# A change to a kernel

A Trainium2 kernel in raw Bass. Each change is traced through the code before it is run; then its result is given, and at the end why.

## The inputs

From the reference program:

~~~python
kernel_name = 'mk_prb_d1_jaxref_r8_d067e6'
~~~

The reference program's inputs, by name, type and shape:

~~~text
L0_attn_x: float32 [2, 1024, 256]
L0_attn_Wq: float32 [256, 2048]
L0_attn_bq: float32 [2048]
L0_attn_Wk: float32 [256, 2048]
L0_attn_bk: float32 [2048]
L0_attn_Wv: float32 [256, 2048]
L0_attn_bv: float32 [2048]
L0_attn_Wo: float32 [2048, 256]
L0_attn_bo: float32 [256]
L0_ffn_gate_W_packed: int32 [2048, 128]
L0_ffn_gate_scales: float32 [2048, 8]
L0_ffn_up_W_packed: int32 [2048, 128]
L0_ffn_up_scales: float32 [2048, 8]
L0_ffn_down_W_packed: int32 [256, 1024]
L0_ffn_down_scales: float32 [256, 64]
~~~

## The kernel

This version passes the check below. Parts that the changes do not touch are left out, as marked.

~~~python
from contextlib import ExitStack
import numpy as np
import concourse.bass as bass
from concourse import mybir
F32, F32R = mybir.dt.float32, mybir.dt.float32r
BF16, I32, F8 = mybir.dt.bfloat16, mybir.dt.int32, mybir.dt.float8e4
ACT = mybir.ActivationFunctionType
ALU = mybir.AluOpType
AX = mybir.AxisListType
P = 128
BATCH, SEQ, DM = 2, 1024, 256
TOK = BATCH * SEQ
HEADS, DH = 16, 128
FF = 2048
QBLOCK = 32
KC = DM // P
NT = TOK // P
N = 512
EPS = 1e-5
SCALE = float(np.float32(1.0) / np.sqrt(np.float32(DH)))
GELU_A, GELU_B = 0.7978845608028654, 0.044715
LOADS = 4
MASKED = -3.0e38
def flat(ap):
    return ap.rearrange("p a b -> p (a b)")
# ... lines 26 to 34 left out
def attention(nc, sh, d, out):
    NH = BATCH * HEADS
    GROUP = N // (SEQ // HEADS)
# ... lines 38 to 40 left out
    QT = N // P
    QUARTER = 2 * P
    LAG = 3
    VSLOTS = 3
    NJ = FF // P
    TC = TOK // N
# ... lines 47 to 49 left out
    ps, ident = sh["ps"], sh["ident"]
    xn_hi, xn_lo = sh["xn_hi"], sh["xn_lo"]
    rows_acc = sh["acc"][:].rearrange("p a (t k) -> p (a t) k", k=DM)
    flat_acc = flat(sh["acc"][:])
    S = [ps[:, 0:2, :], ps[:, 2:4, :]]
    O, M = ps[:, 4, :], ps[:, 7, :]
    T = [ps[:, 5, :], ps[:, 6, :]]
    D = [ps[:, 4, :], ps[:, 5, :]]
    WT = flat(ps[:, 6:8, :])[:, 0:W6]
    with ExitStack() as c:
        sb = lambda name, shape, dt: c.enter_context(nc.sbuf_tensor(name, shape, dt))
        sem = lambda name: c.enter_context(nc.semaphore(name))
# ... lines 62 to 69 left out
        wq_hi, wq_lo = sb("wq_hi", [P, LOADS, KC, DH], F32R), sb("wq_lo", [P, LOADS, KC, DH], F32R)
# ... lines 71 to 74 left out
        with ExitStack() as early:
            eb = lambda name, shape, dt: early.enter_context(nc.sbuf_tensor(name, shape, dt))
# ... lines 77 to 80 left out
            scales = eb("scales", [P, NJ, W6 // QBLOCK], F32)
# ... lines 82 to 84 left out
            bo_col, bo_wide, bo_row = eb("bo_col", [P, KC], F32), eb("bo_wide", [P, KC, P], F32), eb("bo_row", [P, DM], F32)
# ... lines 86 to 93 left out
        x_in = [sem(f"x_in{q}") for q in range(5)]
        raw_in = [sem(f"raw_in{s}") for s in range(2)]
        first_scales_in, scales_in, bo_in, bq_in, kv_bias_in = (
            sem(s) for s in ("first_scales_in", "scales_in", "bo_in", "bq_in", "kv_bias_in"))
        first_scales_ready, scales_ready = sem("first_scales_ready"), sem("scales_ready")
        ident_zeroed, ident_made, ident_b_made, consts_set, bq_scaled_done = (
            sem(s) for s in ("ident_zeroed", "ident_made", "ident_b_made", "consts_set", "bq_scaled_done"))
        stats_done, mean_done, eps_done, rstd_done, rows_done = (
            sem(s) for s in ("stats_done", "mean_done", "eps_done", "rstd_done", "rows_done"))
        bo_wide_done, bo_t_done, bo_row_done, bo_added = (
            sem(s) for s in ("bo_wide_done", "bo_t_done", "bo_row_done", "bo_added"))
        xt_done, xt_hi_done, xt_lo_done = sem("xt_done"), sem("xt_hi_done"), sem("xt_lo_done")
        ints_done, codes_done, w_rows_done = sem("ints_done"), sem("codes_done"), sem("w_rows_done")
        wt_done, wt_hi_done, wt_lo_done = sem("wt_done"), sem("wt_hi_done"), sem("wt_lo_done")
        gu_done, sq_done, inner_done, th_done, gated_done, hid_done = (
            sem(s) for s in ("gu_done", "sq_done", "inner_done", "th_done", "gated_done", "hid_done"))
        hid_hi_done, hid_lo_done, down_done, acc_done = (
            sem(s) for s in ("hid_hi_done", "hid_lo_done", "down_done", "acc_done"))
# ... lines 112 to 115 left out
        wq_hi_done, wq_lo_done, qp_done, q_even_done, q_odd_done = (
            sem(s) for s in ("wq_hi_done", "wq_lo_done", "qp_done", "q_even_done", "q_odd_done"))
# ... lines 118 to 128 left out
        EARLY_AT = {1: "K1", 3: "O0b", 5: "O1a"}
        LATE_AT = {3: "Va"}
        AT = [FIRST_AT[0], EARLY_AT[1], FIRST_AT[2], EARLY_AT[3], LATE_AT[3], EARLY_AT[5], FIRST_AT[6], FIRST_AT[7]]
# ... lines 132 to 139 stand in the diff
            if name[0] == "K":
                return ("K", h + 1, int(name[1])) if h + 1 < NH else None
            if name[0] == "V":
# ... lines 143 to 146 left out
        ORDER += [job_of(h, name) for h in range(NH) for name in AT if job_of(h, name) is not None]
# ... lines 148 to 152 left out
        chunk_no = lambda s, ch: s // TILES * CHUNKS + chunk_of(s % TILES) + ch
# ... lines 154 to 157 left out
        TURNS = [("Q", 0, u) for u in range(8)] + [("F", k, 0) for k in range(STEPS)]
        for h in range(NH):
            for i in range(TILES):
                TURNS.append(("S", h, i))
                TURNS += [("Q", h // GROUP + 1, u) for u in q_steps(h, i)]
        place = {turn: k for k, turn in enumerate(TURNS)}
        bank_of = lambda *turn: S[place[turn] % 2]
        slot_of = lambda j: j % 4
        chunk_j = lambda k: k // (2 * TC) * 2 + k % 2
        half_no = lambda p, b: 2 * p + b + 1
        halves_at = lambda k: (((k - 3) // 2, 0) if k % 2 else ((k - 4) // 2, 1)) if k >= 3 else None
        def v_slots(pair):
            first, second = sorted((2 * pair % VSLOTS, (2 * pair + 1) % VSLOTS))
# ... lines 171 to 179 left out
        def _(sp):
            def load_x(tiles, arrived):
                sp.dma_start(rows_acc[:, tiles, :], x_tiles[:, tiles, :]).then_inc(arrived, 16)
            def load_raw(j):
                wait(sp, ints_done, j - 1)
                slot = j % 2
                dst = raw[:, slot, :]
                rows, cols = slice(j * P, (j + 1) * P), slice(j * P // 2, (j + 1) * P // 2)
                sp.dma_start(dst[:, 0:P], d["gate"][rows, :]).then_inc(raw_in[slot], 16)
                sp.dma_start(dst[:, P:2 * P], d["up"][rows, :]).then_inc(raw_in[slot], 16)
                sp.dma_start(dst[:, 2 * P:3 * P].rearrange("p (c k) -> p c k", c=2),
                             d["down"].rearrange("(c p) k -> p c k", p=P)[:, :, cols]).then_inc(raw_in[slot], 16)
            def load_scales(first, last, arrived, parts):
                for part in parts:
                    if part < 2:
                        dst, src = scales[:, first:last, 8 * part:8 * part + 8], d[("gate_scales", "up_scales")[part]]
                        src = src.rearrange("(j p) b -> p j b", p=P)[:, first:last, :]
                    else:
                        h = part - 2
                        dst = scales[:, first:last, 16 + 4 * h:20 + 4 * h]
                        src = d["down_scales"][h * P:(h + 1) * P, :].rearrange("p (j b) -> p j b", b=4)[:, first:last, :]
                    sp.dma_start(dst, src).then_inc(arrived, 16)
            def load_q_block(n):
                wait(sp, wq_lo_done, n - LOADS + 1)
                sp.dma_start(wq_in[:, n % LOADS, :, :], kv_cols("wq", n % HEADS * DH, DH)
                             ).then_inc(wq_loaded[n % LOADS], 16)
            def load_vw(pair):
                sp.wait_ge(kv_lo_done, pair + 1)
                for h in (2 * pair, 2 * pair + 1):
                    side = v_side(h)
                    sp.dma_start(kv_in[:, :, side * DH:(side + 1) * DH], kv_cols("wv", h % HEADS * DH, DH)
                                 ).then_inc(vw_loaded, 16)
            def load_wo(h):
                wait(sp, wo_lo_done, h)
                rows = slice(h % HEADS * DH, (h % HEADS + 1) * DH)
                sp.dma_start(wo_in[:], d["wo"][rows, :]).then_inc(wo_loaded, 16)
            def load_kw(pair):
                wait(sp, vw_lo_done, pair)
                sp.dma_start(kv_in[:], kv_cols("wk", pair * 2 * DH % (HEADS * DH), 2 * DH)).then_inc(kv_loaded, 16)
            def store(b):
                for half in range(2):
                    for ab in range(2):
                        g = b * (SEQ // P // 2) + 2 * half + ab
                        sp.wait_ge(job_lo_done, nth[("O", b * HEADS + HEADS - 1, half, ab)])
                        sp.dma_start(out.rearrange("(t p) k -> p t k", p=P)[:, 2 * g:2 * g + 2, :],
                                     rows_acc[:, 2 * g:2 * g + 2, :]).then_inc(out_stored, 16)
# ... lines 226 to 245 stand in the diff
            load_vw(0)
            load_kw(1)
            for h in range(NH):
                if h % 2 == 1 and (h + 3) // 2 < NH // 2:
                    load_kw((h + 3) // 2)
                if h == HEADS + 2:
# ... lines 252 to 256 left out
                if new_group(h):
                    o = h // GROUP + 1
                    for n in range(o * HEADS + LOADS, min((o + 1) * HEADS + LOADS, GROUPS * HEADS)):
                        load_q_block(n)
# ... lines 261 to 263 left out
        def _(act):
            def wq_high(n):
                act.wait_ge(wq_loaded[n % LOADS], 16 * (n // LOADS + 1))
                wait(act, qp_done, n - LOADS + 1)
                nc.scalar.activation(flat(wq_hi[:, n % LOADS, :, :]), flat(wq_in[:, n % LOADS, :, :]), ACT.Copy
                                     ).then_inc(wq_hi_done, 1)
            def q_evacuate(o, u):
# ... lines 271 to 273 left out
                act.wait_ge(qp_done, o * HEADS + n + 1)
                dst = q_all[:].rearrange("p m r c -> p (m r) c")[:, :, n:n + 1]
                nc.scalar.activation(dst.rearrange("p a b -> p (a b)"), bank_of("Q", o, u)[:, 1, :], ACT.Identity,
                                     bias=bq_scaled[:, n:n + 1], scale=SCALE).then_inc(q_odd_done, 1)
# ... lines 278 to 281 left out
            def xn_high(g):
                for b in (2 * g, 2 * g + 1):
                    act.wait_ge(xt_done, b + 1)
                    nc.scalar.activation(xn_hi[:, b % KC, g * N:(g + 1) * N], ps[:, xt_bank(b), :], ACT.Copy
                                         ).then_inc(xt_hi_done, 1)
            def weights_high(j):
                act.wait_ge(wt_done, j + 1)
                wait(act, down_done, 4 * (j // 2 - 1) * 2)
                nc.scalar.activation(w_hi[:, slot_of(j), :], WT, ACT.Copy).then_inc(wt_hi_done, 1)
            def hid_high(k):
                act.wait_ge(hid_done, k + 1)
                wait(act, down_done, half_no((k - 4) // 2 if k % 2 == 0 else (k - 5) // 2, 1))
                nc.scalar.activation(hid_hi[:, k % 4, :], act_buf[:, k % 4, :], ACT.Copy).then_inc(hid_hi_done, 1)
            def wo_high(h):
                act.wait_ge(wo_loaded, 16 * (h + 1))
                nc.scalar.activation(wo_hi[:, h % 2, :], wo_in[:], ACT.Copy).then_inc(wo_hi_done, 1)
            def vw_high(pair):
# ... lines 299 to 301 left out
                nc.scalar.activation(flat(vw_hi[:]), flat(kv_in[:]), ACT.Copy).then_inc(vw_hi_done, 1)
            def kw_high(pair):
# ... lines 304 to 306 left out
                nc.scalar.activation(flat(kv_hi[:]), flat(kv_in[:]), ACT.Copy).then_inc(kv_hi_done, 1)
# ... lines 308 to 318 left out
            def q_split(h, half):
# ... lines 320 to 322 left out
                rows = q_all[:, h % GROUP, half * 32:half * 32 + 32, :].rearrange("p r c -> p (r c)")
                nc.scalar.activation(q_hi[:, half, :], rows, ACT.Copy).then_inc(q_hi_done, 1)
            def pt_high(s):
                i = s % TILES
                for ch in range(banks_of(i)):
                    at = chunk_no(s, ch)
                    blocks = min(QT, i + 1 - ch * QT)
                    act.wait_ge(pt_done, at + 1)
                    first = pt_block(i // 2) + ch * QT
                    nc.scalar.activation(
                        pt_hi[:, first:first + blocks, i % 2 * P:(i % 2 + 1) * P],
                        T[at % 2][:, 0:blocks * P].rearrange("p (a b) -> p a b", b=P), ACT.Copy
                    ).then_inc(pt_hi_done, 1)
            def o_high(h, half):
                act.wait_ge(pv_done, 4 * h + 2 * half + 2)
                nc.scalar.activation(o_hi[:], O, ACT.Identity, bias=bv[:, h % HEADS:h % HEADS + 1]
                                     ).then_inc(o_hi_done, 1)
            def exps(s):
                act.wait_ge(max_done, s + 1)
                width = (s % TILES + 1) * P
                nc.scalar.activation(probs[:, s % 4, 0:width], probs[:, s % 4, 0:width], ACT.Exp,
                                     bias=neg_max[:, s % 16:s % 16 + 1], scale=-1.0,
                                     accum_out=row_sum[:, s % 16:s % 16 + 1]).then_inc(exp_done, 1)
            act.dma_start(rows_acc[:, 2:4, :], x_tiles[:, 2:4, :]).then_inc(x_in[1], 16)
            act.dma_start(wq_in[:, 1, :, :], kv_cols("wq", DH, DH)).then_inc(wq_loaded[1], 16)
            act.dma_start(bq[:], d["bq"]).then_inc(bq_in, 16)
            act.dma_start(rows_acc[:, 8:12, :], x_tiles[:, 8:12, :]).then_inc(x_in[3], 16)
            wq_high(0)
# ... lines 351 to 370 stand in the diff
            for k in range(STEPS):
                act.wait_ge(gu_done, k + 1)
                wait(act, hid_lo_done, k - 3)
                nc.scalar.activation(act_buf[:, k % 4, :], bank_of("F", k, 0)[:, 0, :], ACT.Square,
                                     scale=float(np.sqrt(GELU_B))).then_inc(sq_done, 1)
                if k > 0:
                    hid_high(k - 1)
# ... lines 378 to 385 stand in the diff
                    vw_high(0)
                evacuate(TAIL.get(k))
                if k == STEPS - 2:
                    act.wait_ge(wt_done, NJ)
# ... lines 390 to 392 left out
            for s in range(NH * TILES):
# ... lines 394 to 401 left out
                if i == 1:
                    act.wait_ge(scores_done, s)
                    q_split(h, 1)
                    if new_group(h):
                        wq_high((h + 1) // GROUP * HEADS)
                        wq_high((h + 1) // GROUP * HEADS + 1)
# ... lines 408 to 433 left out
        def _(pool):
# ... lines 435 to 437 left out
            def vw_low(pair):
                low(flat(vw_lo[:]), flat(kv_in[:]), flat(vw_hi[:]), vw_hi_done, pair + 1, vw_lo_done)
            def kw_low(pair):
                low(flat(kv_lo[:]), flat(kv_in[:]), flat(kv_hi[:]), kv_hi_done, pair + 1, kv_lo_done)
            def wq_low(n):
                slot = n % LOADS
                low(flat(wq_lo[:, slot, :, :]), flat(wq_in[:, slot, :, :]), flat(wq_hi[:, slot, :, :]), wq_hi_done, n + 1,
                    wq_lo_done)
            def q_low(h, half):
                rows = q_all[:, h % GROUP, half * 32:half * 32 + 32, :].rearrange("p r c -> p (r c)")
                low(q_lo[:, half, :], rows, q_hi[:, half, :], q_hi_done, 2 * h + half + 1, q_lo_done)
            def rstds(g):
                pool.wait_ge(eps_done, g + 1)
                tiles = slice(4 * g, 4 * g + 4)
                nc.gpsimd.tensor_tensor(rstd[:, tiles], var_eps[:, tiles], minus_half[:, tiles], ALU.pow
                                        ).then_inc(rstd_done, 1)
            def make_codes(j):
                pool.wait_ge(ints_done, j + 1)
                wait(pool, w_rows_done, j)
                nc.gpsimd.tensor_tensor(codes[:], mag[:], sgn[:], ALU.add).then_inc(codes_done, 1)
            def make_rows(j):
                pool.wait_ge(codes_done, j + 1)
                wait(pool, wt_done, j)
                if j == 0:
                    pool.wait_ge(first_scales_ready, 1)
                if j == 2:
                    pool.wait_ge(scales_ready, 1)
                values = codes[:].bitcast(F8).rearrange("p (b k four) -> p b k four", k=QBLOCK, four=4)[:, :, :, 0]
                scale = scales[:, j:j + 1, :].rearrange("p a b -> p b a").to_broadcast([P, W6 // QBLOCK, QBLOCK])
                nc.gpsimd.tensor_tensor(w_rows[:].rearrange("p (b k) -> p b k", k=QBLOCK), values, scale, ALU.mult
# ... lines 468 to 474 stand in the diff
            nc.gpsimd.memset(sh["ident_b"][:], 0.0).then_inc(sh["masks_zeroed"], 1)
            pool.wait_ge(sh["masks_zeroed"], 1)
            nc.gpsimd.affine_select(out=sh["ident_b"][:], in_=sh["ident_b"][:], compare_op=ALU.not_equal, fill=1.0, base=0,
                                    pattern=[[-1, P]], channel_multiplier=1).then_inc(ident_b_made, 1)
            nc.gpsimd.memset(ident[:], 0.0).then_inc(ident_zeroed, 1)
# ... lines 480 to 482 left out
            nc.gpsimd.affine_select(out=ident[:], in_=ident[:], compare_op=ALU.not_equal, fill=1.0, base=0,
                                    pattern=[[-1, P]], channel_multiplier=1).then_inc(ident_made, 1)
            nc.gpsimd.memset(mask_row[:], 0.0).then_inc(mask_zeroed, 1)
            pool.wait_ge(mask_zeroed, 1)
            nc.gpsimd.affine_select(out=mask_row[:, SEQ - P:SEQ], in_=mask_row[:, SEQ - P:SEQ], compare_op=ALU.is_ge,
# ... lines 488 to 523 stand in the diff
                    vw_low(0)
                if k == STEPS - 2:
                    pool.wait_ge(wt_done, NJ)
                    q_low(0, 0)
            for s in range(NH * TILES):
                h, i = divmod(s, TILES)
                at = slice(s % 16, s % 16 + 1)
# ... lines 531 to 534 left out
                nc.gpsimd.tensor_tensor(row, row, inv_sum[:, at].to_broadcast([P, (i + 1) * P]),
                                        ALU.mult).then_inc(probs_done, 1)
# ... lines 537 to 541 left out
                    low(wo_lo[:, h % 2, :], wo_in[:], wo_hi[:, h % 2, :], wo_hi_done, h + 1, wo_lo_done)
                if i == (6 if new_group(h) else 4) and h + 1 < NH:
                    q_low(h + 1, 0)
                if i == 5 and h % 2 == 0 and h // 2 + 1 < NH // 2:
# ... lines 546 to 558 stand in the diff
                nc.vector.tensor_scalar(var_eps[:, 4 * g:4 * g + 4], mean_var[:, 4 * g:4 * g + 4, 1], EPS, None,
                                        ALU.add).then_inc(eps_done, 1)
            def rows(g):
                dve.wait_ge(rstd_done, g + 1)
                wait(dve, xt_done, KC * (g - 1))
                for t in range(4 * g, 4 * g + 4):
                    nc.vector.tensor_scalar(xn_rows[:, g % 2, t % 4, :], rows_acc[:, t, :], mean_var[:, t, 0:1],
                                            rstd[:, t:t + 1], ALU.subtract, ALU.mult).then_inc(rows_done, 1)
            def xn_low(g):
                for b in (2 * g, 2 * g + 1):
                    ch = b % KC
                    dve.wait_ge(xt_hi_done, b + 1)
                    nc.vector.tensor_tensor(xn_lo[:, ch, g * N:(g + 1) * N], ps[:, xt_bank(b), :],
                                            xn_hi[:, ch, g * N:(g + 1) * N].bitcast(F32), ALU.subtract
                                            ).then_inc(xt_lo_done, 1)
            def integer(j, part):
                slot = j % 2
                if part == 0:
                    dve.wait_ge(raw_in[slot], j // 2 * 48 + 48)
                    wait(dve, codes_done, j)
                dst = mag if part < 2 else sgn
                pairs = dst[:].rearrange("p (k two) -> p k two", two=2)
                first, op0, second, op1 = (
                    (7, ALU.bitwise_and, 2, ALU.logical_shift_left), (2, ALU.logical_shift_right, 28, ALU.bitwise_and),
                    (8, ALU.bitwise_and, 4, ALU.logical_shift_left), (128, ALU.bitwise_and, None, None))[part]
                if second is None:
                    ins = nc.vector.tensor_scalar(pairs[:, :, part % 2], raw[:, slot, :], first, None, op0)
                else:
                    ins = nc.vector.tensor_scalar(pairs[:, :, part % 2], raw[:, slot, :], first, second, op0, op1)
                if part == 3:
                    ins.then_inc(ints_done, 1)
            def weights_low(j):
                dve.wait_ge(wt_hi_done, j + 1)
                nc.vector.tensor_tensor(w_lo[:, slot_of(j), :], WT, w_hi[:, slot_of(j), :].bitcast(F32), ALU.subtract
# ... lines 593 to 599 stand in the diff
                nc.vector.tensor_tensor(sums, D[b], sums, ALU.add).then_inc(acc_done, 1)
            def evacuate(job):
                if job is None:
                    return
                if job[0] == "K":
                    _, h, half = job
                    dve.wait_ge(job_hi_done, nth_hi[job])
                    cols = slice(half * N, (half + 1) * N)
                    ins = nc.vector.scalar_tensor_tensor(
                        k_lo[h % 2][:, cols], M, bk[:, h % HEADS:h % HEADS + 1],
                        k_hi[h % 2][:, cols].bitcast(F32), ALU.add, ALU.subtract)
# ... lines 611 to 614 left out
                else:
                    _, h, half, ab = job
                    dve.wait_ge(job_done, nth[job])
                    g = h // HEADS * (SEQ // P // 2) + 2 * half + ab
                    sums = flat_acc[:, g * PAIR:(g + 1) * PAIR]
                    ins = nc.vector.tensor_tensor(sums, M, sums, ALU.add)
                ins.then_inc(job_lo_done, 1)
            def wq_low(n):
                dve.wait_ge(wq_hi_done, n + 1)
                slot = n % LOADS
                nc.vector.tensor_tensor(
                    flat(wq_lo[:, slot, :, :]), flat(wq_in[:, slot, :, :]), flat(wq_hi[:, slot, :, :]).bitcast(F32),
                    ALU.subtract).then_inc(wq_lo_done, 1)
            def q_evacuate(o, u):
                n = 2 * u
                dve.wait_ge(qp_done, o * HEADS + n + 1)
                dst = q_all[:].rearrange("p m r c -> p (m r) c")[:, :, n:n + 1]
                nc.vector.tensor_scalar(dst.rearrange("p a b -> p (a b)"), bank_of("Q", o, u)[:, 0, :], bq[:, n:n + 1],
                                        SCALE, ALU.add, ALU.mult).then_inc(q_even_done, 1)
            def q_step(o, u):
                for n in (2 * u + 2, 2 * u + 3):
                    if n < HEADS:
                        wq_low(o * HEADS + n)
                if u == 0:
                    dve.wait_ge(q_lo_done, 2 * GROUP * o)
                q_evacuate(o, u)
            def pt_low(s, ch):
                i = s % TILES
                at = chunk_no(s, ch)
                blocks = min(QT, i + 1 - ch * QT)
                dve.wait_ge(pt_hi_done, at + 1)
                first = pt_block(i // 2) + ch * QT
                where = (slice(None), slice(first, first + blocks), slice(i % 2 * P, (i % 2 + 1) * P))
                nc.vector.tensor_tensor(pt_lo[where], T[at % 2][:, 0:blocks * P].rearrange("p (a b) -> p a b", b=P),
                                        pt_hi[where].bitcast(F32), ALU.subtract).then_inc(pt_lo_done, 1)
            def o_low(h, half):
# ... lines 651 to 690 stand in the diff
                nc.vector.scalar_tensor_tensor(at, at, 1.0, gate, ALU.add, ALU.mult).then_inc(inner_done, 1)
                if k and halves_at(k - 1):
                    add_down(*halves_at(k - 1))
                dve.wait_ge(th_done, k + 1)
# ... lines 695 to 702 stand in the diff
                    dve.wait_ge(kv_bias_in, 32)
                evacuate(TAIL.get(k))
            add_down(*halves_at(STEPS - 1))
# ... lines 706 to 710 left out
            for s in range(NH * TILES):
# ... lines 712 to 728 left out
                nc.vector.tensor_tensor_reduce(
                    probs[:, s % 4, 0:width], flat(bank_of("S", h, i))[:, 0:width], mask_row[:, SEQ - width:SEQ],
                    -1.0, -MASKED, ALU.add, ALU.min, neg_max[:, s % 16:s % 16 + 1]).then_inc(max_done, 1)
# ... lines 732 to 737 left out
                if i == 1 and new_group(h):
                    wq_low((h + 1) // GROUP * HEADS)
                    wq_low((h + 1) // GROUP * HEADS + 1)
                for u in q_steps(h, i):
                    q_step(h // GROUP + 1, u)
            def pt_lows(s):
                for ch in range(banks_of(s % TILES)):
                    pt_low(s, ch)
# ... lines 746 to 755 left out
        def _(pe):
# ... lines 757 to 765 left out
                    pe.wait_ge(q_even_done, a * GROUP + b + 1)
                    pe.wait_ge(q_odd_done, a * GROUP + b + 1)
            def idle(products):
# ... lines 769 to 782 stand in the diff
                for b in range(6):
                    last = nc.tensor.transpose(WT[:, b * P:(b + 1) * P], w_rows[:, b * P:(b + 1) * P], ident[:])
                last.then_inc(wt_done, 1)
            def gate_up(k):
                j, tc = chunk_j(k), k // 2 % TC
                bank_free("F", k, 0)
                if tc == 0:
                    pe.wait_ge(wt_lo_done, j + 1)
                if k < 2 * TC:
                    pe.wait_ge(xt_lo_done, KC * (tc + 1))
                cols = slice(tc * N, (tc + 1) * N)
                for n in range(2):
                    for ch in range(KC):
                        part = slice((2 * n + ch) * P, (2 * n + ch + 1) * P)
                        last = split_matmul(nc, bank_of("F", k, 0)[:, n, :], w_hi[:, slot_of(j), part],
                                            w_lo[:, slot_of(j), part], xn_hi[:, ch, cols], xn_lo[:, ch, cols],
                                            ch == 0, ch == KC - 1)
# ... lines 800 to 805 stand in the diff
                    cols = slice((2 * b + t) * P, (2 * b + t + 1) * P)
                    for k in (2 * p, 2 * p + 1):
                        slot = slot_of(chunk_j(k))
                        last = split_matmul(nc, D[b][:, t * DM:(t + 1) * DM], hid_hi[:, k % 4, cols], hid_lo[:, k % 4, cols],
                                            w_hi[:, slot, 4 * P:W6], w_lo[:, slot, 4 * P:W6], k == 2 * p, k == 2 * p + 1)
                last.then_inc(down_done, 1)
            def project_k(h, half):
                pe.wait_ge(kv_lo_done, h // 2 + 1)
                first = h // HEADS * SEQ + half * N
                part, cols = slice(h % 2 * DH, (h % 2 + 1) * DH), slice(first, first + N)
                for ch in range(KC):
                    last = split_matmul(nc, M, kv_hi[:, ch, part], kv_lo[:, ch, part], xn_hi[:, ch, cols],
                                        xn_lo[:, ch, cols], ch == 0, ch == KC - 1)
                return last
            def project_v(pair, j):
                pe.wait_ge(vw_lo_done, pair + 1)
                for t in range(2):
                    first = pair * 2 // HEADS * SEQ + (2 * j + t) * P
                    part = slice(first, first + P)
                    for ch in range(KC):
                        last = split_matmul(nc, M[:, t * 2 * DH:(t + 1) * 2 * DH], xn_hi[:, ch, part],
                                            xn_lo[:, ch, part], vw_hi[:, ch, :], vw_lo[:, ch, :], ch == 0, ch == KC - 1)
                return last
            def output(h, half, ab):
                pe.wait_ge(wo_lo_done, h + 1)
                pe.wait_ge(o_lo_done, 2 * h + half + 1)
                for t in range(2):
                    cols = slice((2 * ab + t) * P, (2 * ab + t + 1) * P)
                    last = split_matmul(nc, M[:, t * DM:(t + 1) * DM], o_hi[:, cols], o_lo[:, cols], wo_hi[:, h % 2, :],
                                        wo_lo[:, h % 2, :], True, True)
                return last
            def run(job):
                if job is None:
                    return
                wait(pe, job_lo_done, nth[job] - 1)
                last = {"K": project_k, "V": project_v, "O": output}[job[0]](*job[1:])
                last.then_inc(job_done, 1)
            def q_step(o, u):
                bank_free("Q", o, u)
                cols = slice(o * N, (o + 1) * N)
                for v in range(2):
                    n = o * HEADS + 2 * u + v
                    pe.wait_ge(wq_lo_done, n + 1)
                    for ch in range(KC):
                        last = split_matmul(nc, bank_of("Q", o, u)[:, v, :], wq_hi[:, n % LOADS, ch, :],
# ... lines 851 to 856 stand in the diff
                if i == 0:
                    pe.wait_ge(job_lo_done, nth[("K", h, 1)])
                if i % QT == 0:
                    pe.wait_ge(q_lo_done, 2 * h + i // QT + 1)
                half, cols = i // QT, slice(i % QT * P, (i % QT + 1) * P)
                for bank in range(i // QT + 1):
                    width = min(N, (i + 1) * P - bank * N)
                    keys = slice(bank * N, bank * N + width)
                    last = split_matmul(nc, bank_of("S", h, i)[:, bank, 0:width], q_hi[:, half, cols], q_lo[:, half, cols],
                                        k_hi[h % 2][:, keys], k_lo[h % 2][:, keys], True, True)
                last.then_inc(scores_done, 1)
            def transposes(s):
                i = s % TILES
                pe.wait_ge(probs_done, s + 1)
                if s == 0:
                    pe.wait_ge(acc_done, STEPS)
                for ch in range(banks_of(i)):
                    at = chunk_no(s, ch)
                    wait(pe, pt_lo_done, at - 1)
                    for n in range(min(QT, i + 1 - ch * QT)):
                        b = ch * QT + n
                        last = nc.tensor.transpose(T[at % 2][:, n * P:(n + 1) * P], probs[:, s % 4, b * P:(b + 1) * P],
                                                   ident[:])
                    last.then_inc(pt_done, 1)
            def with_v(h, q):
# ... lines 882 to 885 left out
                for s in range(2 * q + 2):
                    first = P if s == 2 * q + 1 else 0
                    out_ = O[:, q % 2 * QUARTER + first:(q % 2 + 1) * QUARTER]
                    b = pt_block(q) + s
                    last = split_matmul(nc, out_, v_hi[:, h % VSLOTS, s, :], v_lo[:, h % VSLOTS, s, :],
# ... lines 891 to 920 stand in the diff
            down(*halves_at(STEPS + 1))
            down(*halves_at(STEPS + 2))
            for s in range(NH * TILES):
# ... lines 924 to 933 left out
                for u in q_steps(h, i):
                    q_step(h // GROUP + 1, u)
# ... lines 936 to 945 left out
def layer(nc, d, out):
    with ExitStack() as c:
        sb = lambda name, shape, dt: c.enter_context(nc.sbuf_tensor(name, shape, dt))
        sh = {
            "xn_hi": sb("xn_hi", [P, KC, TOK], F32R), "xn_lo": sb("xn_lo", [P, KC, TOK], F32R),
            "acc": sb("acc", [P, KC, TOK], F32), "ident": sb("ident", [P, P], F32),
            "ps": c.enter_context(nc.psum_tensor("ps", [P, 8, N], F32)),
        }
        sem = lambda name: c.enter_context(nc.semaphore(name))
# ... lines 955 to 961 left out
        sh["wq_loaded"] = [sem(f"wq_loaded{s}") for s in range(LOADS)]
# ... lines 963 to 989 left out
~~~

## The check

Each version is built for the chip and then run in the instruction-level simulator with its race detector on. The run must end, and the outputs must be finite and agree with the reference within bounds. A version can fail by a data race, a semaphore race, a deadlock, NaN or inf, wrong values, a read of memory that it has not written, or a refusal by the build. The simulator fills memory that was never written with NaN and refuses most reads of bytes that still belong to an earlier tile. The race detector takes semaphore waits and drains, with what follows from them, as order. Queue order serves between TensorE's matmuls and transposes, except in the row-tile case below; on another engine it does not order a compute instruction's write after an earlier compute instruction's read, whatever the distance. It also counts as data races, when nothing orders them, two engines on one PSUM bank and 32-partition quadrant, reads included; two matmuls from different row tiles of one tiling mode into one bank and quadrant; and two Pool instructions in which different Q7 cores both read or both write the same 16 partitions, the cores being counted from each operand's start partition. A wait on an engine's compute instruction covers its earlier compute instructions. Most reads of SBUF or PSUM bytes last written under another tensor's name are refused, padding included.

## Change 1, to the kernel above

~~~diff
--- before.py
+++ after.py
@@ -132,8 +132,11 @@
         EAGER = (1, 3)
         Q_AFTER = {2: (0,), 3: (1,), 4: (2, 3), 5: (4, 5), 6: (6, 7)}
         TAIL = {STEPS - 3: ("K", 0, 0), STEPS - 2: ("K", 0, 1), STEPS - 1: ("V", 0, 0), STEPS: ("V", 0, 1)}
-        X_AFTER_Q = {0: 1, 3: 2, 5: 3}
-        W_AFTER_Q = {4: 0, 6: 1}
+        X_AFTER_Q = {2: 1, 4: 2}
+        W_AFTER_Q = {3: 0, 5: 1}
+        X_AFTER_F = {0: 3}
+        BO_WIDE_AT, BO_ROW_AT = 9, 12
+        ADD_BIAS_AT = {14: 0, 26: 1, 34: 2, 46: 3}
         def job_of(h, name):
             if name is None:
                 return None
@@ -226,20 +229,27 @@
             load_x(slice(0, 2), x_in[0])
             load_q_block(0)
             load_x(slice(4, 8), x_in[2])
-            load_raw(0)
-            load_scales(0, 2, first_scales_in, range(4))
             load_q_block(2)
             load_q_block(3)
+            load_raw(0)
+            load_q_block(4)
+            load_q_block(5)
+            load_scales(0, 2, first_scales_in, range(4))
+            load_x(slice(12, 16), x_in[4])
             load_raw(1)
-            load_x(slice(12, 16), x_in[4])
+            for n in range(6, HEADS):
+                load_q_block(n)
+                if n in (6, 8, 10, 12):
+                    load_scales(2, NJ, scales_in, ((n - 6) // 2,))
+                if n == 9:
+                    load_raw(2)
+            load_raw(3)
             sp.dma_start(bo_col[:], d["bo"]).then_inc(bo_in, 16)
             for name in ("bk", "bv"):
                 sp.dma_start(sh[name][:], d[name]).then_inc(kv_bias_in, 16)
-            for n in range(4, HEADS + LOADS):
+            for n in range(HEADS, HEADS + LOADS):
                 load_q_block(n)
-                if n in (9, 11, 13, 15):
-                    load_scales(2, NJ, scales_in, ((n - 9) // 2,))
-            for j in range(2, NJ):
+            for j in range(4, NJ):
                 load_raw(j)
             load_kw(0)
             load_wo(0)
@@ -351,20 +361,19 @@
             wq_high(1)
             act.wait_ge(bq_in, 16)
             nc.scalar.activation(bq_scaled[:], bq[:], ACT.Copy, scale=SCALE).then_inc(bq_scaled_done, 1)
-            act.wait_ge(first_scales_in, 64)
-            nc.scalar.activation(flat(scales[:, 0:2, :]), flat(scales[:, 0:2, :]), ACT.Copy, scale=64.0
-                                 ).then_inc(first_scales_ready, 1)
             xn_high(0)
             act.wait_ge(bq_scaled_done, 1)
             for u in range(8):
                 q_ahead(0, u)
                 q_evacuate(0, u)
+                if u == 0:
+                    act.wait_ge(first_scales_in, 64)
+                    nc.scalar.activation(flat(scales[:, 0:2, :]), flat(scales[:, 0:2, :]), ACT.Copy, scale=64.0
+                                         ).then_inc(first_scales_ready, 1)
                 if u in X_AFTER_Q:
                     xn_high(X_AFTER_Q[u])
                 if u in W_AFTER_Q:
                     weights_high(W_AFTER_Q[u])
-            act.wait_ge(bo_t_done, 1)
-            nc.scalar.activation(bo_row[:], M[:, 0:DM], ACT.Copy).then_inc(bo_row_done, 1)
             act.wait_ge(scales_in, 64)
             nc.scalar.activation(flat(scales[:, 2:NJ, :]), flat(scales[:, 2:NJ, :]), ACT.Copy, scale=64.0
                                  ).then_inc(scales_ready, 1)
@@ -378,8 +387,13 @@
                 act.wait_ge(inner_done, k + 1)
                 nc.scalar.activation(act_buf[:, k % 4, :], act_buf[:, k % 4, :], ACT.Tanh, scale=GELU_A
                                      ).then_inc(th_done, 1)
+                if k - 1 in X_AFTER_F:
+                    xn_high(X_AFTER_F[k - 1])
                 if k % 4 == 3 and 2 + k // 4 < NJ:
                     weights_high(2 + k // 4)
+                if k == BO_ROW_AT:
+                    act.wait_ge(bo_t_done, 1)
+                    nc.scalar.activation(bo_row[:], M[:, 0:DM], ACT.Copy).then_inc(bo_row_done, 1)
                 if k == STEPS - 8:
                     kw_high(0)
                 if k == STEPS - 6:
@@ -468,7 +482,7 @@
                                         ).then_inc(w_rows_done, 1)
             def add_bias(g):
                 pool.wait_ge(bo_row_done, 1)
-                pool.wait_ge(rows_done, 4 * g + 4)
+                pool.wait_ge(acc_done, half_no(g * (TC + 1), 1))
                 rows = rows_acc[:, 4 * g:4 * g + 4, :]
                 bias = bo_row[:].rearrange("p (a k) -> p a k", a=1).to_broadcast([P, 4, DM])
                 nc.gpsimd.tensor_tensor(rows, rows, bias, ALU.add).then_inc(bo_added, 1)
@@ -488,36 +502,32 @@
                                     fill=MASKED, base=0, pattern=[[-1, P]], channel_multiplier=1
                                     ).then_inc(mask_made, 1)
             wq_low(0)
-            wq_low(1)
             pool.wait_ge(consts_set, 2)
             rstds(0)
-            pool.wait_ge(rows_done, 4)
-            make_codes(0)
+            wq_low(1)
             rstds(1)
             for u in range(8):
                 for n in (2 * u + 2, 2 * u + 3):
                     if n < HEADS:
                         wq_low(n)
-                if u == 0:
-                    make_rows(0)
-                if u in (2, 4):
-                    rstds(u // 2 + 1)
-                if u == 5:
-                    make_codes(1)
-                    make_rows(1)
-            make_codes(2)
+                if u in (1, 3, 6):
+                    make_codes({1: 0, 3: 1, 6: 2}[u])
+                if u in (2, 4, 7):
+                    make_rows({2: 0, 4: 1, 7: 2}[u])
+                if u in (2, 5):
+                    rstds({2: 2, 5: 3}[u])
             for k in range(STEPS):
                 j = 2 + k // 4
                 if k % 4 == 0 and 2 < j < NJ:
                     make_codes(j)
-                if k % 4 == 1 and j < NJ:
+                if k % 4 == 1 and 2 < j < NJ:
                     make_rows(j)
                 pool.wait_ge(hid_hi_done, k + 1)
                 wait(pool, down_done, half_no((k - 4) // 2 if k % 2 == 0 else (k - 5) // 2, 1))
                 nc.gpsimd.tensor_tensor(hid_lo[:, k % 4, :], act_buf[:, k % 4, :], hid_hi[:, k % 4, :].bitcast(F32), ALU.subtract
                                         ).then_inc(hid_lo_done, 1)
-                if k in (0, 2, 4, 6):
-                    add_bias(k // 2)
+                if k in ADD_BIAS_AT:
+                    add_bias(ADD_BIAS_AT[k])
                 if k == STEPS - 8:
                     kw_low(0)
                 if k == STEPS - 5:
@@ -546,13 +556,13 @@
                     kw_low(h // 2 + 1)
         @block.vector
         def _(dve):
-            def statistics(g):
-                tiles = range(4 * g, 4 * g + 4)
-                for t in tiles:
-                    if t in (0, 2) or g and t % 4 == 0:
-                        dve.wait_ge(x_in[t // 2 if g == 0 else g + 1], 16)
+            def statistics(first, last):
+                for t in range(first, last):
+                    if t in (0, 2) or t >= 4 and t % 4 == 0:
+                        dve.wait_ge(x_in[t // 2 if t < 4 else t // 4 + 1], 16)
                     nc.vector.bn_stats(stats[:, t, :], rows_acc[:, t, :]).then_inc(stats_done, 1)
-                for t in tiles:
+            def variances(g):
+                for t in range(4 * g, 4 * g + 4):
                     dve.wait_ge(stats_done, t + 1)
                     nc.vector.bn_aggr(mean_var[:, t, :], stats[:, t, :]).then_inc(mean_done, 1)
                 dve.wait_ge(mean_done, 4 * g + 4)
@@ -593,7 +603,7 @@
                                         ).then_inc(wt_lo_done, 1)
             def add_down(p, b):
                 tc = p % TC
-                if p < TC:
+                if p == tc * (TC + 1) + TC:
                     dve.wait_ge(bo_added, tc + 1)
                 dve.wait_ge(down_done, half_no(p, b))
                 sums = flat_acc[:, (2 * tc + b) * PAIR:(2 * tc + b + 1) * PAIR]
@@ -651,40 +661,40 @@
                 dve.wait_ge(o_hi_done, 2 * h + half + 1)
                 nc.vector.scalar_tensor_tensor(o_lo[:], O, bv[:, h % HEADS:h % HEADS + 1],
                                                o_hi[:].bitcast(F32), ALU.add, ALU.subtract).then_inc(o_lo_done, 1)
-            statistics(0)
-            for part in range(4):
-                integer(0, part)
+            def integers(j):
+                for part in range(4):
+                    integer(j, part)
+            statistics(0, 4)
+            variances(0)
+            statistics(4, 6)
             rows(0)
-            statistics(1)
+            statistics(6, 8)
+            variances(1)
             xn_low(0)
-            dve.wait_ge(bo_in, 16)
-            for h in range(KC):
-                nc.vector.tensor_scalar(bo_wide[:, h, :], ident[:], 0.0, bo_col[:, h:h + 1], ALU.mult, ALU.add
-                                        ).then_inc(bo_wide_done, 1)
-            rows(1)
+            integers(0)
             dve.wait_ge(bq_in, 16)
             for u in range(8):
                 q_evacuate(0, u)
                 if u == 0:
+                    rows(1)
+                if u == 1:
+                    statistics(8, 12)
+                    variances(2)
+                if u == 2:
                     xn_low(1)
-                    statistics(2)
-                if u == 1:
-                    for part in range(4):
-                        integer(1, part)
-                if u == 2:
+                    integers(1)
+                if u == 3:
                     rows(2)
-                    statistics(3)
-                if u == 3:
+                    weights_low(0)
+                if u == 4:
+                    statistics(12, 16)
+                    variances(3)
                     xn_low(2)
-                if u == 4:
+                if u == 5:
+                    integers(2)
+                    weights_low(1)
+                if u == 6:
                     rows(3)
-                    weights_low(0)
-                if u == 5:
-                    xn_low(3)
-                if u == 6:
-                    weights_low(1)
-                    for part in range(4):
-                        integer(2, part)
             for k in range(STEPS):
                 at, (gate, up) = act_buf[:, k % 4, :], (bank_of("F", k, 0)[:, n, :] for n in range(2))
                 dve.wait_ge(sq_done, k + 1)
@@ -695,8 +705,15 @@
                 nc.vector.scalar_tensor_tensor(at, at, 1.0, gate, ALU.add, ALU.mult).then_inc(gated_done, 1)
                 dve.wait_ge(gated_done, k + 1)
                 nc.vector.scalar_tensor_tensor(at, at, 0.5, up, ALU.mult, ALU.mult).then_inc(hid_done, 1)
+                if k - 1 in X_AFTER_F:
+                    xn_low(X_AFTER_F[k - 1])
                 if 3 + k // 4 < NJ:
                     integer(3 + k // 4, k % 4)
+                if k == BO_WIDE_AT:
+                    dve.wait_ge(bo_in, 16)
+                    for h in range(KC):
+                        nc.vector.tensor_scalar(bo_wide[:, h, :], ident[:], 0.0, bo_col[:, h:h + 1], ALU.mult, ALU.add
+                                                ).then_inc(bo_wide_done, 1)
                 if k % 4 == 3 and 2 + k // 4 < NJ:
                     weights_low(2 + k // 4)
                 if k == STEPS - 3:
@@ -769,14 +786,15 @@
                 for _ in range(products):
                     nc.tensor.matmul(M[:, 0:P], sh["ident_b"][:], sh["ident_b"][:], start=True, stop=True)
             def transpose_xn(g):
-                pe.wait_ge(rows_done, 4 * g + 4)
                 wait(pe, xt_lo_done, KC * g)
-                for b in (2 * g, 2 * g + 1):
-                    for t in range(4):
+                for t in range(4):
+                    pe.wait_ge(rows_done, 4 * g + t + 1)
+                    for b in (2 * g, 2 * g + 1):
                         ch = b % KC
                         last = nc.tensor.transpose(ps[:, xt_bank(b), t * P:(t + 1) * P],
                                                    xn_rows[:, g % 2, t, ch * P:(ch + 1) * P], ident[:])
-                    last.then_inc(xt_done, 1)
+                        if t == 3:
+                            last.then_inc(xt_done, 1)
             def transpose_weights(j):
                 pe.wait_ge(w_rows_done, j + 1)
                 wait(pe, wt_lo_done, j)
@@ -800,6 +818,8 @@
                 last.then_inc(gu_done, 1)
             def down(p, b):
                 pe.wait_ge(hid_lo_done, 2 * p + 2)
+                if p == 0:
+                    pe.wait_ge(xt_lo_done, KC * TC)
                 if p:
                     pe.wait_ge(acc_done, half_no(p - 1, b))
                 for t in range(2):
@@ -851,6 +871,20 @@
                                             wq_lo[:, n % LOADS, ch, :], xn_hi[:, ch, cols], xn_lo[:, ch, cols],
                                             ch == 0, ch == KC - 1)
                     last.then_inc(qp_done, 1)
+            def first_q_step():
+                for v in range(2):
+                    pe.wait_ge(wq_lo_done, v + 1)
+                    for ch in range(KC):
+                        pe.wait_ge(xt_hi_done, ch + 1)
+                        for w in (wq_hi, wq_lo):
+                            nc.tensor.matmul(bank_of("Q", 0, 0)[:, v, :], w[:, v, ch, :], xn_hi[:, ch, 0:N],
+                                             start=ch == 0 and w is wq_hi, stop=False)
+                for v in range(2):
+                    for ch in range(KC):
+                        pe.wait_ge(xt_lo_done, ch + 1)
+                        last = nc.tensor.matmul(bank_of("Q", 0, 0)[:, v, :], wq_hi[:, v, ch, :], xn_lo[:, ch, 0:N],
+                                                start=False, stop=ch == KC - 1)
+                    last.then_inc(qp_done, 1)
             def scores(s):
                 h, i = divmod(s, TILES)
                 bank_free("S", h, i)
@@ -891,30 +925,35 @@
                                         pt_hi[:, b, first:], pt_lo[:, b, first:], s == 0, s == 2 * q + 1)
                 last.then_inc(pv_done, 1)
             pe.wait_ge(ident_b_made, 1)
-            idle(96)
+            idle(86)
             pe.wait_ge(ident_made, 1)
             transpose_xn(0)
-            idle(16)
-            pe.wait_ge(xt_lo_done, KC)
+            idle(6)
             for u in range(8):
-                q_step(0, u)
+                if u:
+                    q_step(0, u)
+                else:
+                    first_q_step()
                 if u in X_AFTER_Q:
                     transpose_xn(X_AFTER_Q[u])
                 if u in W_AFTER_Q:
                     transpose_weights(W_AFTER_Q[u])
-            pe.wait_ge(bo_wide_done, KC)
-            pe.wait_ge(wt_lo_done, 2)
-            for h in range(KC):
-                last = nc.tensor.transpose(M[:, h * P:(h + 1) * P], bo_wide[:, h, :], ident[:])
-            last.then_inc(bo_t_done, 1)
             for k in range(STEPS):
                 gate_up(k)
                 if halves_at(k):
                     down(*halves_at(k))
+                if k in X_AFTER_F:
+                    transpose_xn(X_AFTER_F[k])
                 if k % 4 == 2 and 2 + k // 4 < NJ:
-                    if k == 2:
+                    if k > BO_ROW_AT:
                         pe.wait_ge(bo_row_done, 1)
                     transpose_weights(2 + k // 4)
+                if k == BO_ROW_AT:
+                    pe.wait_ge(bo_wide_done, KC)
+                    pe.wait_ge(wt_lo_done, 2 + k // 4)
+                    for h in range(KC):
+                        last = nc.tensor.transpose(M[:, h * P:(h + 1) * P], bo_wide[:, h, :], ident[:])
+                    last.then_inc(bo_t_done, 1)
                 run(TAIL.get(k))
             down(*halves_at(STEPS))
             run(TAIL[STEPS])
~~~

### Trace

1. Hunks in diff order.
- Schedule tables: X_AFTER_Q, W_AFTER_Q, X_AFTER_F, BO_WIDE_AT = 9, BO_ROW_AT = 12, ADD_BIAS_AT.
- SP: load order of x, wq, raw, scales; x_in, wq_loaded, raw_in, scales_in.
- ACT: first scaling moves into u == 0, bo_row copy moves to k == 12, xn_high(3) goes to k == 1.
- Pool: add_bias waits on acc_done in place of rows_done; codes, rows, rstds are reordered; add_bias runs at k = 14, 26, 34, 46.
- DVE: statistics is split from variances; add_down waits bo_added at another p; preamble reordered; bo_wide at k == 9; xn_low(3) at k == 1.
- PE: transpose_xn loops t outside; down(0, b) waits xt_lo_done; first_q_step is new; bo transposes move to k == 12 in M (bank 7); idle counts change.

2. SP order. load_q_block(4) waits wq_lo_done 1 and (5) waits 2. Pool gives the second after rstds(0), which needs eps_done 1 from variances(0), which needs x_in[0] and x_in[1]. x_in[0] is issued first on SP and x_in[1] on ACT. ACT's wait for first_scales_in sits at u == 0, and SP reaches those loads after wq_lo_done 2. ACT has issued wq_high(1) before the loop, so no cycle. load_raw(2) at n == 9 waits ints_done 1, given by integers(0) before DVE's u loop. load_raw(3) waits 2. raw_in[0] goes 48, then 96, and the second load is issued only after the first was awaited. The first scales_in part is at n = 6 and the last at n = 12, which waits wq_lo_done 9. This closes.

3. Statistics. Waits at t = 0, 2, 4, 8, 12 go to x_in[0], [1], [2], [3], [4] (`t // 4 + 1` for t >= 4). That matches the loads of tiles 0:2, 2:4, 4:8, 8:12, 12:16. variances(1) waits stats_done 5..8 after statistics(6, 8). Closed.

4. u loop, engines side by side.
- Pool u = 1 make_codes(0) needs ints_done 1. DVE u = 2 integers(1) needs codes_done 1, and Pool u = 3 make_codes(1) needs ints_done 2.
- Pool u = 2 make_rows(0) needs first_scales_ready from ACT u = 0. PE transposes weights 0 after q_step 3. Pool u = 4 make_rows(1) needs wt_done 1.
- DVE u = 5 integers(2) needs codes_done 2 and raw_in[0] 96. Pool u = 6 make_codes(2) needs ints_done 3. Pool u = 7 make_rows(2) needs scales_ready, given by ACT after its loop; all 16 wq_low are already issued by then, so ACT can finish.
- rows(3) at u = 6 needs rstd_done 4 (Pool u = 5, after eps_done 4 at DVE u = 4) and xt_done 4.
No cycle here.

5. first_q_step. v = 0 and v = 1 use separate banks of S[0], each with one start on ch == 0 with wq_hi and a stop at the last. The terms are hi·hi, lo·hi, hi·lo. The PSUM page of the Trainium skill says a first_mm clears the bits of its own bank only, so the interleaved groups do not disturb each other. xn_hi is guarded by xt_hi_done ch + 1, xn_lo by xt_lo_done ch + 1. qp_done rises 1, 2. Turn 0 has no predecessor in the bank. Closed.

6. transpose_xn. Both increments come at t == 3, b = 2g then 2g + 1. The tensor engine page of the Trainium skill states that matmuls complete in program order, so each covers its bank. xt_bank's definition is left out. The new wait `pe.wait_ge(xt_lo_done, KC * TC)` in down(0, b) keeps D banks 4 and 5 behind the last xn_low, in case they are shared.

7. Did the removed rows_done wait leave add_down(0, 0) writing acc after DVE reads of acc with no order? down_done 1 follows PE's xt_lo_done 8 and its rows_done 16, and rows_done 16 covers earlier DVE reads, bn_stats included. Ordered.

8. M at k = 12. Weights 4 are transposed into WT at k = 10; wt_lo_done 5 comes from DVE k = 11, and PE waits `2 + 12 // 4` = 5. The next WT write, at k = 14, waits bo_row_done 1. Bank 7 is safe. bo_wide from DVE k = 9 precedes it.

9. add_bias arithmetic. TC = 2048 / 512 = 4. add_bias(g) waits acc_done half_no(5g, 1): for g = 0 that is 2. add_down waits bo_added tc + 1 at `p == tc * (TC + 1) + TC`: p = 4, 9, 14, 19 for tc 0, 1, 2, 3. The accumulators match, and the bias is added between p = 5g and p = 5g + 4. As data order this is sound. The open question is whether Pool reaches add_bias(g) before DVE needs it.

10. DVE reaches p = 4 where? `if k and halves_at(k - 1): add_down(*halves_at(k - 1))`. halves_at(11) = ((11 - 3) // 2, 0) = (4, 0), so at DVE k = 12 the wait is bo_added >= 1. This stands before `dve.wait_ge(th_done, k + 1)` and before the instruction that increments hid_done to 13.

11. Pool gives bo_added 1 in add_bias(0), at `ADD_BIAS_AT` key 14. Ahead of it in Pool's stream at k = 12 stands `pool.wait_ge(hid_hi_done, k + 1)`, that is 13, and at k = 14 it is 15. ACT's hid_high(12) opens with `act.wait_ge(hid_done, k + 1)` = 13. hid_done 13 comes only from DVE k = 12, after the add_down that is waiting.

12. Could another increment break the chain? bo_added is incremented only in add_bias, and its one printed call for g = 0 is at key 14. ACT itself can pass its k = 12 bo_row copy: inner_done 13 precedes add_down on DVE, and PE's k = 12 needs only hid_lo_done 10 and acc_done 8 for down(4, 1). So bo_row_done arrives, yet Pool cannot get to its use. Pool stops at its k = 12 hid_hi wait, ACT at k = 13 (in its hid_high(12) or before it), DVE at k = 12. The cycle is closed: DVE bo_added → Pool hid_hi_done → ACT hid_done → DVE.

13. The other groups have the same shape: p = 9 falls at DVE k = 22 against Pool 26, p = 14 at 32 against 34, p = 19 at 42 against 46. In the version before, the waits were for p = 0..3, with add_bias at Pool k = 0, 2, 4, 6. add_down(0, 0) falls at DVE k = 4 and needs bias 0 from Pool k = 0; p = 3 falls at DVE k = 10 and needs Pool k = 6. That one moves; this one does not.

14. Weighing. The steps before k = 12 show no race in the printed lines, with xt_bank and bank_free unseen. The cycle in steps 10 to 12 depends on no timing, so every schedule stops there. The forecast is a hang in the feed-forward loop at step 12, with DVE waiting for bo_added to reach 1.

Verdict before the run: it deadlocks (chance of passing: 3 in 100).

### Result

The version deadlocked.

~~~text
DeadlockException: Deadlock detected!
simulate(): machine quiescent with 40 timeline(s) still parked — deadlock:
  core 0 I-132: parked on SemWait { wait: SyncWait { sync_type: semaphore, id: 141, ant_name: Some("ints_done"), wait_mode: sem_ge_imm, wait_value: Some(7), wait_reg: None }, receive_overhead_ns: 0 }
  core 0 I-3325: parked on SemWait { wait: SyncWait { sync_type: semaphore, id: 153, ant_name: Some("hid_hi_done"), wait_mode: sem_ge_imm, wait_value: Some(13), wait_reg: None }, receive_overhead_ns: 8 }
  core 0 I-5093: parked on SemWait { wait: SyncWait { sync_type: semaphore, id: 137, ant_name: Some("bo_added"), wait_mode: sem_ge_imm, wait_value: Some(1), wait_reg: None }, receive_overhead_ns: 11 }
  core 0 I-609: parked on SemWait { wait: SyncWait { sync_type: semaphore, id: 152, ant_name: Some("hid_done"), wait_mode: sem_ge_imm, wait_value: Some(13), wait_reg: None }, receive_overhead_ns: 4 }
  core 0 I-8333: parked on SemWait { wait: SyncWait { sync_type: semaphore, id: 156, ant_name: Some("acc_done"), wait_mode: sem_ge_imm, wait_value: Some(9), wait_reg: None }, receive_overhead_ns: 29 }
[cut]
~~~

## Trying a fix

Steps 10 to 12 found this cycle: bo_added 1 is DVE's wait at p = 4, hid_hi_done 13 Pool's before key 14, hid_done 13 ACT's; acc_done 9 is PE's, waiting behind DVE. Step 13's shape repeats for every group. Both acc waits must move one round later.

~~~diff
--- before.py
+++ after.py
@@ -483,5 +483,5 @@
             def add_bias(g):
                 pool.wait_ge(bo_row_done, 1)
-                pool.wait_ge(acc_done, half_no(g * (TC + 1), 1))
+                pool.wait_ge(acc_done, half_no(g * (TC + 1) + TC, 1))
                 rows = rows_acc[:, 4 * g:4 * g + 4, :]
                 bias = bo_row[:].rearrange("p (a k) -> p a k", a=1).to_broadcast([P, 4, DM])
@@ -604,5 +604,5 @@
             def add_down(p, b):
                 tc = p % TC
-                if p == tc * (TC + 1) + TC:
+                if p == tc * (TC + 1) + 2 * TC:
                     dve.wait_ge(bo_added, tc + 1)
                 dve.wait_ge(down_done, half_no(p, b))
~~~

Pool's keys 14, 26, 34, 46 now follow the DVE steps 13, 23, 33, 43 that supply acc_done 10, 20, 30, 40, and precede the DVE steps 20, 30, 40, 50 that wait for bo_added. Between p = 5g + 4 and 5g + 8 no other product touches group g, so add_bias stays exclusive. The remaining risk is a race the deadlock hid, in xt_bank, bank_free or reused early memory, whose lines are left out. Chance of passing: 88 in 100.

The patched version passed the check.

The pass confirms that both hunks together clear the cycle and that no later fault shows in the simulator; the patched version was not run on a chip. Neither hunk was run alone. The patch cures the fault and keeps `ADD_BIAS_AT`; it gives up nothing of the change's reordering. "Both acc waits must move" is too strong: DVE's wait is on bo_added, and by the printed order keys 11, 21, 31, 41 alone would also serve (not run).

## Why change 1 failed

The deciding rule comes from the code: each engine waits in its own program order, so a producer must not need, before its increment, what its consumer issues after the wait. Before the change the bias waited on `rows_done`, not on the accumulation, and Pool added it before the first product of its group. The Trainium skill's page on debugging hangs lists unsatisfiable waits as a cause, so a chip would hang too (not run).

The trace in hindsight. The forecast was right; steps 10 to 12 decided it. The result settles step 12's doubt about ACT: it is parked on hid_done 13, which belongs to its k = 13, so it did pass its k = 12 bo_row copy. PE parked on acc_done 9, in down(5, 0) at k = 13, shows that down(4, 1) and the k = 12 transposes were issued. Steps 2 to 8 bear on parts that the patched version shares; its pass supports them in the simulator. Step 14 names `xt_bank` and `bank_free` as unseen.

To carry over. When a change moves work on one engine to a later loop trip, find the trip at which the consuming engine waits for it, and check that the producer, up to its increment, needs nothing the consumer issues after that wait, directly or through another engine. Here Pool's trip 14 served a wait at DVE's trip 12.
